# Attention-to-experts handover reordered, ring banks shared longer, first weight load split, last activation residual moved to another engine

A Trainium2 kernel in raw Bass, reviewed for correctness before it was run.

## The reference

~~~python
import numpy as np
import jax
import jax.numpy as jnp
def _softmax(x, axis=-1):
    return jax.nn.softmax(x, axis=axis)
def _gelu(x):
    return jax.nn.gelu(x, approximate=True)
def _silu(x):
    return jax.nn.silu(x)
def _sigmoid(x):
    return jax.nn.sigmoid(x)
def _layernorm(x, axis=-1, eps=1e-05):
    m = jnp.mean(x, axis=axis, keepdims=True)
    v = jnp.var(x, axis=axis, keepdims=True)
    return (x - m) / jnp.sqrt(v + eps)
def _scatter_add(tgt, idx, src, axis=0):
    return tgt.at[idx].add(src)
def _segment_sum(src, seg, n):
    return jax.ops.segment_sum(src, seg, n)
kernel_name = 'mk_vit_tower_d1_tok_img1024_r4_8557c3'
def setup_inputs(seed: int=0):
    np.random.seed(seed)
    _w = jnp.asarray
    def _rec_inputs():
        import jax
        import jax.numpy as jnp
        _rk = jax.random.key(seed)
        x = -0.000222058 + 0.999998 * jax.random.normal(jax.random.fold_in(_rk, 1), (64, 3, 64, 64), jnp.float32)
        return x
    x = _rec_inputs()
    def _L0_tok_setup():
        import jax, jax.numpy as jnp
        import numpy as np
        IMG, PS, C, OUT = (64, 16, 3, 256)
        NP = IMG // PS
        IN_FEAT = C * PS * PS
        key = jax.random.key(seed)
        k1, k2, k3, k4 = jax.random.split(key, 4)
        x = jax.random.normal(k1, (128, C, IMG, IMG), dtype=jnp.float32)
        W = jax.random.normal(k2, (OUT, IN_FEAT), dtype=jnp.float32) / np.sqrt(IN_FEAT)
        b = jax.random.normal(k3, (OUT,), dtype=jnp.float32) * 0.01
        pos_emb = jax.random.normal(k4, (NP * NP, OUT), dtype=jnp.float32)
        return {'x': x, 'W': W, 'b': b, 'pos_emb': pos_emb}
    _L0_tok_all = _L0_tok_setup()
    _L0_tok_in = {k: v for k, v in _L0_tok_all.items() if k in ('W', 'b', 'pos_emb')}
    del _L0_tok_all
    def _L0_attn_setup():
        import jax, jax.numpy as jnp
        import numpy as np
        N_HEADS = 16
        LN_EPS = 1e-05
        def _rope_tables(T, d_head, dtype):
            i = jnp.arange(1, d_head // 2 + 1, dtype=dtype)
            thetas = jnp.repeat(1000.0 ** (-2.0 * i / d_head), 2)
            pos = jnp.arange(1, T + 1, dtype=dtype)
            args = pos[:, None] * thetas[None, :]
            return (jnp.sin(args), jnp.cos(args))
        def _apply_rope(x, sin, cos):
            x_odd = x[..., ::2]
            x_even = x[..., 1::2]
            x_sin = jnp.stack([-x_even, x_odd], axis=-1).reshape(x.shape)
            return x * cos + x_sin * sin
        key = jax.random.key(seed)
        k1, k2, k3 = jax.random.split(key, 3)
        B, T, C = (2, 512, 256)
        x = jax.random.normal(k1, (B, T, C), dtype=jnp.float32)
        w_in = jax.random.normal(k2, (3 * C, C), dtype=jnp.float32) * 0.02
        w_out = jax.random.normal(k3, (C, C), dtype=jnp.float32) * 0.02
        ln_gamma = jnp.ones((C,), dtype=jnp.float32)
        ln_beta = jnp.zeros((C,), dtype=jnp.float32)
        return {'x': x, 'w_in': w_in, 'w_out': w_out, 'ln_gamma': ln_gamma, 'ln_beta': ln_beta}
    _L0_attn_all = _L0_attn_setup()
    _L0_attn_in = {k: v for k, v in _L0_attn_all.items() if k in ('w_in', 'w_out', 'ln_gamma', 'ln_beta')}
    del _L0_attn_all
    def _L0_ffn_setup():
        import jax, jax.numpy as jnp
        import numpy as np
        SWIGLU_ALPHA = 1.702
        SWIGLU_LIMIT = 7.0
        TOP_K = 4
        key = jax.random.key(seed)
        k = jax.random.split(key, 5)
        B, S, D, E, I = (2, 256, 256, 8, 512)
        return {'hidden_states': jax.random.normal(k[0], (B, S, D), dtype=jnp.float32), 'router_weight': jax.random.normal(k[1], (E, D), dtype=jnp.float32) * 0.02, 'router_bias': jnp.zeros((E,), dtype=jnp.float32), 'gate_up_proj': jax.random.normal(k[2], (E, 2 * I, D), dtype=jnp.float32) * 0.02, 'gate_up_proj_bias': jnp.zeros((E, 2 * I), dtype=jnp.float32), 'down_proj': jax.random.normal(k[3], (E, D, I), dtype=jnp.float32) * 0.02, 'down_proj_bias': jnp.zeros((E, D), dtype=jnp.float32)}
    _L0_ffn_all = _L0_ffn_setup()
    _L0_ffn_in = {k: v for k, v in _L0_ffn_all.items() if k in ('router_weight', 'router_bias', 'gate_up_proj', 'gate_up_proj_bias', 'down_proj', 'down_proj_bias')}
    del _L0_ffn_all
    return {'x': x, 'L0_tok_W': _L0_tok_in['W'], 'L0_tok_b': _L0_tok_in['b'], 'L0_tok_pos_emb': _L0_tok_in['pos_emb'], 'L0_attn_w_in': _L0_attn_in['w_in'], 'L0_attn_w_out': _L0_attn_in['w_out'], 'L0_attn_ln_gamma': _L0_attn_in['ln_gamma'], 'L0_attn_ln_beta': _L0_attn_in['ln_beta'], 'L0_ffn_router_weight': _L0_ffn_in['router_weight'], 'L0_ffn_router_bias': _L0_ffn_in['router_bias'], 'L0_ffn_gate_up_proj': _L0_ffn_in['gate_up_proj'], 'L0_ffn_gate_up_proj_bias': _L0_ffn_in['gate_up_proj_bias'], 'L0_ffn_down_proj': _L0_ffn_in['down_proj'], 'L0_ffn_down_proj_bias': _L0_ffn_in['down_proj_bias']}
def reference(x, L0_tok_W, L0_tok_b, L0_tok_pos_emb, L0_attn_w_in, L0_attn_w_out, L0_attn_ln_gamma, L0_attn_ln_beta, L0_ffn_router_weight, L0_ffn_router_bias, L0_ffn_gate_up_proj, L0_ffn_gate_up_proj_bias, L0_ffn_down_proj, L0_ffn_down_proj_bias):
    import jax
    import jax.numpy as jnp
    def _L0_tok_ref(x, W, b, pos_emb):
        import jax, jax.numpy as jnp
        import numpy as np
        IMG, PS, C, OUT = (64, 16, 3, 256)
        NP = IMG // PS
        IN_FEAT = C * PS * PS
        B = x.shape[0]
        p = x.reshape(B, C, NP, PS, NP, PS).transpose(0, 1, 2, 4, 3, 5)
        p = p.transpose(0, 2, 3, 1, 4, 5)
        p = p.reshape(B, NP * NP, IN_FEAT)
        out = jnp.einsum('bnf,of->bno', p, W) + b + pos_emb
        return out
    def _L0_attn_ref(x, w_in, w_out, ln_gamma, ln_beta):
        import jax, jax.numpy as jnp
        import numpy as np
        N_HEADS = 16
        LN_EPS = 1e-05
        def _rope_tables(T, d_head, dtype):
            i = jnp.arange(1, d_head // 2 + 1, dtype=dtype)
            thetas = jnp.repeat(1000.0 ** (-2.0 * i / d_head), 2)
            pos = jnp.arange(1, T + 1, dtype=dtype)
            args = pos[:, None] * thetas[None, :]
            return (jnp.sin(args), jnp.cos(args))
        def _apply_rope(x, sin, cos):
            x_odd = x[..., ::2]
            x_even = x[..., 1::2]
            x_sin = jnp.stack([-x_even, x_odd], axis=-1).reshape(x.shape)
            return x * cos + x_sin * sin
        B, T, C = x.shape
        H = N_HEADS
        d_head = C // H
        scale = 1.0 / jnp.sqrt(jnp.asarray(d_head, dtype=x.dtype))
        qkv = jnp.einsum('btc,oc->bto', x, w_in)
        q, k, v = jnp.split(qkv, 3, axis=-1)
        q = q.reshape(B, T, H, d_head).transpose(0, 2, 1, 3)
        k = k.reshape(B, T, H, d_head).transpose(0, 2, 1, 3)
        v = v.reshape(B, T, H, d_head).transpose(0, 2, 1, 3)
        sin, cos = _rope_tables(T, d_head, x.dtype)
        q_rope = _apply_rope(q, sin, cos)
        k_rope = _apply_rope(k, sin, cos)
        att_num = jnp.exp(jnp.einsum('bhqd,bhkd->bhqk', q_rope, k_rope) * scale)
        att_den = jnp.sum(jnp.exp(jnp.einsum('bhqd,bhkd->bhqk', q, k) * scale), axis=-1, keepdims=True)
        att = att_num / att_den
        y = jnp.einsum('bhqk,bhkd->bhqd', att, v)
        y = y.transpose(0, 2, 1, 3).reshape(B, T, C)
        y = jnp.einsum('btc,oc->bto', y, w_out)
        h = y + x
        mu = jnp.mean(h, axis=-1, keepdims=True)
        var = jnp.var(h, axis=-1, keepdims=True)
        return (h - mu) / jnp.sqrt(var + LN_EPS) * ln_gamma + ln_beta
    def _L0_ffn_ref(hidden_states, router_weight, router_bias, gate_up_proj, gate_up_proj_bias, down_proj, down_proj_bias):
        import jax, jax.numpy as jnp
        import numpy as np
        SWIGLU_ALPHA = 1.702
        SWIGLU_LIMIT = 7.0
        TOP_K = 4
        B, S, D = hidden_states.shape
        E = router_weight.shape[0]
        x = hidden_states.reshape(-1, D)
        N = x.shape[0]
        logits = x @ router_weight.T + router_bias
        topk_logits, topk_idx = jax.lax.top_k(logits, TOP_K)
        topk_w = jax.nn.softmax(topk_logits.astype(jnp.float32), axis=-1)
        combine = jnp.zeros((N, E), dtype=jnp.float32)
        combine = combine.at[jnp.arange(N)[:, None], topk_idx].set(topk_w)
        gate_up = jnp.einsum('nd,ejd->nej', x, gate_up_proj) + gate_up_proj_bias
        gate, up = jnp.split(gate_up, 2, axis=-1)
        gate = jnp.minimum(gate, SWIGLU_LIMIT)
        up = jnp.clip(up, -SWIGLU_LIMIT, SWIGLU_LIMIT)
        act = (up + 1.0) * gate * jax.nn.sigmoid(SWIGLU_ALPHA * gate)
        out = jnp.einsum('nei,edi->ned', act, down_proj) + down_proj_bias
        y = jnp.einsum('ned,ne->nd', out, combine.astype(out.dtype))
        return y.reshape(B, S, D)
    h = _L0_tok_ref(x, L0_tok_W, L0_tok_b, L0_tok_pos_emb)
    h = h + _L0_attn_ref(_layernorm(h, axis=-1), L0_attn_w_in, L0_attn_w_out, L0_attn_ln_gamma, L0_attn_ln_beta)
    h = h + _L0_ffn_ref(_layernorm(h, axis=-1), L0_ffn_router_weight, L0_ffn_router_bias, L0_ffn_gate_up_proj, L0_ffn_gate_up_proj_bias, L0_ffn_down_proj, L0_ffn_down_proj_bias)
    return h
_drawn_inputs = setup_inputs
def setup_inputs(seed=0):
    import zlib
    import numpy as np
    out = dict(_drawn_inputs(seed))
    spreads = {'L0_attn_ln_gamma': (1.0, 0.2),
     'L0_attn_ln_beta': (0.0, 0.1),
     'L0_ffn_router_bias': (0.0, 0.758),
     'L0_ffn_gate_up_proj_bias': (0.0, 0.8),
     'L0_ffn_down_proj_bias': (0.0, 0.399)}
    factors = {'L0_tok_b': 7.697,
     'L0_attn_w_in': 5.359,
     'L0_attn_w_out': 5.183,
     'L0_ffn_router_weight': 2.945,
     'L0_ffn_gate_up_proj': 3.302,
     'L0_ffn_down_proj': 3.138}
    for name, (base, spread) in spreads.items():
        noise = np.random.default_rng([zlib.crc32(name.encode()), seed]).standard_normal(out[name].shape)
        drawn = base * np.exp(spread * noise) if base else spread * noise
        out[name] = jnp.asarray(drawn.astype(out[name].dtype))
    for name, factor in factors.items():
        out[name] = (out[name] * factor).astype(out[name].dtype)
    return out
~~~

## The kernel before

This version passed the check below.

Parts that the change does not touch are left out, as marked.

~~~python
from contextlib import ExitStack
import numpy as np
import concourse.bass as bass
from concourse import mybir
P = 128
ALU = mybir.AluOpType
ACT = mybir.ActivationFunctionType
AX = mybir.AxisListType.X
F32 = mybir.dt.float32
F32R = mybir.dt.float32r
BF16 = mybir.dt.bfloat16
IMAGES, CH, IMG, PS = 64, 3, 64, 16
GRID = IMG // PS
SEQ = GRID * GRID
TOK = IMAGES * SEQ
NT = TOK // P
HALF = TOK // 2
TPH = NT // 2
D = 256
DK = D // P
FEAT = CH * PS * PS
FK = FEAT // P
HEADS, DH = 16, 16
SCALE = 1.0 / 4.0
EXPERTS, INNER, TOPK = 8, 512, 4
IC = INNER // P
ALPHA, LIMIT = 1.702, 7.0
EPS = 1e-5
QKV = 5 * D
GU = DK * 2 * INNER
WCOLS = GU + IC * D
WROW = WCOLS + 2 * IC
PIECE = 512
PIECES = WCOLS // PIECE
GU_PIECES = GU // PIECE
C_ID, C_MASK, C_EVEN, C_ODD, C_COS, C_SIN, C_TRI = 0, 128, 160, 161, 162, 178, 194
C_COLS = C_TRI + EXPERTS * EXPERTS
def stages():
# ... lines 39 to 42 left out
    qq, kk = ("q", "qs"), ("k", "ks")
    order = [("tok", 0), ("tok", 1), ("norm1", 0), ("tok", 2), ("wsplit", 0), ("norm1", 1), ("x1T", 0), ("tok", 3),
             ("norm1", 2), ("x1T", 1), ("tok", 4), ("norm1", 3), ("x1T", 2), ("x1T", 3), ("wsplit", 1), ("tok", 5)]
    for c in range(DK):
        order += chunk(0, c, qq + kk)
    order += values(0)
    while_scores = {0: [("norm1", 4), ("norm1", 5)], 1: [("norm1", 6)], 2: [("norm1", 7)]}
    while_weights = {0: [("x1T", 4), ("tok", 6)], 1: [("x1T", 5), ("tok", 7), ("x1T", 6)],
# ... lines 51 to 53 left out
    before_mix = {5: [("logits", 0)], 6: [("split", 3), ("split", 4)]}
    for t in range(NT):
        if t == NT - 1:
            order += [("router", 0)]
        order += [("scores", t)]
        if t >= 2:
            order += [("spread3", t - 2)]
        if t >= 1:
            order += [("yT", t - 1)]
        order += while_scores.get(t, [])
        if t >= 2:
            order += [("norm3", t - 2)]
        order += [("mask", t)]
        if t >= 2:
            order += [("x2T", t - 2)]
        order += while_weights.get(t, [])
        if t >= 1:
            order += [("proj", t - 1)]
        order += [("den", t)] + before_mix.get(t, [])
        if t >= 1:
            order += [("norm2", t - 1)]
        order += [("mix", t)]
    last = NT - 1
    order += [("spread3", last - 1), ("step", 0), ("yT", last), ("norm3", last - 1), ("x2T", last - 1), ("proj", last),
              ("norm2", last), ("step", 1), ("spread3", last), ("norm3", last), ("step", 2), ("x2T", last),
              ("step", 3), ("logits", 1), ("step", 4), ("lgT", 1), ("router", 1), ("cTf", 1), ("cT", 1),
              ("step", 5), ("share1", 0), ("step", 6), ("step", 7)]
    return order
def tensor_stages(order):
    for late, step in (([("x2T", NT - 1)], 3), ([("cTf", 1), ("cT", 1)], 5)):
        order = [s for s in order if s not in late]
        at = order.index(("step", step)) + 1
        order = order[:at] + late + order[at:]
    return order
RELEASES = {"tok": 1, "x1T": 1, "q": 2, "qs": 1, "k": 2, "ks": 1, "v": 1, "yT": 1, "proj": 1, "x2T": 1, "logits": 1,
            "lgT": 1, "cT": 1, "cTf": 1, "mix": 4, "out": 1}
RING = 4
LAG = 3
def build(nc, A_x, A_wtok, A_tokb, A_pos, A_wqkv, A_wo, A_gamma, A_beta, A_rw, A_rb, A_wffn, A_bdown, A_const,
          A_sel, out):
    order = stages()
    pe_order = tensor_stages(order)
    sums = [s for s in order if s[0] in ("qs", "ks")]
    jobs = [s for s in pe_order if s[0] in RELEASES]
    overlapped = {s for s in pe_order[pe_order.index(("step", 0)):] if s[0] in RELEASES}
    outputs = [("out", t) for t in range(NT)]
    number = {job: n for n, job in enumerate(jobs + outputs)}
    place, through, before, total = {}, {}, {}, [0] * RING
    turn = 0
    def put(job, used):
        place[job] = used
        before[job] = {b: total[b] for b in used}
        for b in used:
            total[b] += RELEASES[job[0]] // len(used)
        through[job] = {b: total[b] for b in used}
    for job in jobs:
        if job[0] == "mix":
            put(job, [0, 1, 2, 3])
        elif job in overlapped:
            put(job, [RING - 1])
        else:
            put(job, [turn % RING])
            turn += 1
    experts_from = list(total)
    for job in outputs:
        put(job, [2 if job[1] < TPH else job[1] % RING])
    with ExitStack() as ctx:
        def sb(name, shape, dt=F32):
            return ctx.enter_context(nc.sbuf_tensor(name, shape, dt))
        def sem(name):
            return ctx.enter_context(nc.semaphore(name))
        banks = [ctx.enter_context(nc.psum_tensor(f"bank{i}", [P, 512], F32)) for i in range(RING)]
        scores = ctx.enter_context(nc.psum_tensor("scores", [P, 4, 512], F32))
        gate_ps, up_ps = [scores[:, 0, :], scores[:, 1, :]], [scores[:, 2, :], scores[:, 3, :]]
        y_ps = [banks[0], banks[1]]
        share_ps = [banks[2], banks[3]]
        const = sb("const", [P, C_COLS])
        ident = const[:, C_ID:C_ID + P]
        even, odd = const[:, C_EVEN:C_EVEN + 1], const[:, C_ODD:C_ODD + 1]
# ... lines 133 to 144 left out
        raw = [sb(f"raw{i}", [P, WROW]) for i in range(2)]
        patches = raw[0][:, 0:4 * FK * P].rearrange("p (b k n) -> p b k n", b=4, k=FK)
        bias = [sb(f"bias{i}", [P, 2 * IC]) for i in range(2)]
        whi = [sb(f"whi{i}", [P, WCOLS], F32R) for i in range(2)]
        wlo = [sb(f"wlo{i}", [P, WCOLS], F32R) for i in range(2)]
        xh = sb("xh", [P, DK, TOK], F32R)
        xl = sb("xl", [P, DK, TOK], F32R)
        h = sb("h", [P, NT, D])
        x1 = sb("x1", [P, NT, D])
        yacc = sb("yacc", [P, DK, TOK])
        wtok = yacc[:, :, 0:FK * D // DK].rearrange("p c (k n) -> p c k n", n=D)
# ... lines 156 to 165 left out
        wql = halves[:, DK * QKV:2 * DK * QKV].rearrange("p (c n) -> p c n", c=DK)
        ah = halves[:, 0:2048].rearrange("p (b n) -> p b n", b=4)
        al = halves[:, 2048:4096].rearrange("p (b n) -> p b n", b=4)
        work = sb("work", [P, 10 * 512])
        wk = work[:, :].rearrange("p (s b n) -> p s b n", s=5, b=2)
        gate, tanh, up, act = wk[:, 0], wk[:, 1], wk[:, 2], wk[:, 3]
        e_sb = work[:, 0:2048].rearrange("p (b i y n) -> p b i y n", b=2, i=4, y=2)
        p_sb = work[:, 2048:3072].rearrange("p (b i n) -> p b i n", b=2, i=4)
# ... lines 174 to 178 left out
        rden = sb("rden", [P, 2, HEADS])
        stat = sb("stat", [P, 3, NT, 6])
        mv = sb("mv", [P, 3, NT, 2])
        ve = sb("ve", [P, 3, NT, 1])
        rstd = sb("rstd", [P, 3, NT, 1])
        power = sb("power", [P, 1])
        offset = sb("offset", [P, 2 * IC])
        lg = sb("lg", [P, NT, EXPERTS])
        lmax = sb("lmax", [P, NT])
        ex = sb("ex", [P, NT, EXPERTS])
        above, equal = (a[:, 0:TPH * EXPERTS * EXPERTS] for a in (pos, tokb))
        rank = sb("rank", [P, NT, EXPERTS])
        comb = sb("comb", [P, NT, EXPERTS])
        rest = sb("rest", [P, NT, EXPERTS])
        parts = sb("parts", [P, NT, 3, EXPERTS], BF16)
        cT = sb("cT", [P, TOK], BF16)
        flat_x1 = x1[0:EXPERTS].rearrange("p t n -> p (t n)")
        cTf = [flat_x1[:, 0:HALF], flat_x1[:, 3 * HALF:4 * HALF]]
        lgT = [flat_x1[:, HALF:2 * HALF], flat_x1[:, 2 * HALF:3 * HALF]]
        wtok_in, const_in, rows_in, wqkv_in, small_in = (sem(n) for n in ("wtok_in", "const_in", "rows_in",
                                                                         "wqkv_in", "small_in"))
        patch_in = [sem(f"patch_in{i}") for i in range(4)]
        raw_in = [sem(f"raw_in{i}") for i in range(2)]
        ready = sem("ring_ready")
        free = [sem(f"ring_free{i}") for i in range(RING)]
        chain, pchain, cz_ready = sem("dve_chain"), sem("pool_chain"), sem("cz_ready")
        wqh_ready, rwh_ready, rwl_ready = sem("wqh_ready"), sem("rwh_ready"), sem("rwl_ready")
        wql_ready = [sem(f"wql_ready{i}") for i in range(DK)]
        share_ready, zeroed = sem("share_ready"), sem("zeroed")
        identb_ready = sem("identb_ready")
        var_ready = [sem(f"var_ready{i}") for i in range(3)]
        rstd_ready = [sem(f"rstd_ready{i}") for i in range(3)]
        x1_ready, xhi_ready, x2_ready, x2hi_ready = sem("x1_ready"), sem("xhi_ready"), sem("x2_ready"), sem("x2hi_ready")
        roped = sem("roped")
        scored, exped, p_ready, den_ready = sem("scored"), sem("exped"), sem("p_ready"), sem("den_ready")
        plain_ready, zn_ready, h1_ready = sem("plain_ready"), sem("zn_ready"), sem("h1_ready")
        lsub_ready, ex_ready = sem("lsub_ready"), sem("ex_ready")
        comb_ready, parts_ready = sem("comb_ready"), sem("parts_ready")
        whi_ready, wlo_ready, bias_ready = sem("whi_ready"), sem("wlo_ready"), sem("bias_ready")
        gu_ready, gate_done, up_done, tanh_done = sem("gu_ready"), sem("gate_done"), sem("up_done"), sem("tanh_done")
        s_done, m_done, a_done = sem("s_done"), sem("m_done"), sem("a_done")
        ah_ready, al_ready, down_done, y_added = sem("ah_ready"), sem("al_ready"), sem("down_done"), sem("y_added")
        out_done = sem("out_done")
        def bank(job):
            return banks[place[job][0]]
        def arrived(eng, job):
            eng.wait_ge(ready, number[job] + 1)
        def freed(job):
            return free[place[job][0]]
        def taken(eng, job):
            for b in place[job]:
                eng.wait_ge(free[b], through[job][b])
        block = ctx.enter_context(nc.Block())
        @block.sync
        def _(sp):
            sp.dma_start(wtok, A_wtok.rearrange("p (c k) n -> p c k n", c=DK)).then_inc(wtok_in, 16)
            sp.dma_start(patches[:, 0], A_x[0]).then_inc(patch_in[0], 16)
            sp.dma_start(patches[:, 1], A_x[1]).then_inc(patch_in[1], 16)
            sp.dma_start(pos[:], A_pos).then_inc(rows_in, 16)
            sp.dma_start(tokb[:], A_tokb.partition_broadcast(P)).then_inc(rows_in, 16)
            sp.dma_start(const[:], A_const).then_inc(const_in, 16)
            sp.dma_start(patches[:, 2], A_x[2]).then_inc(patch_in[2], 16)
            sp.dma_start(raw[1][:, 0:DK * QKV], A_wqkv).then_inc(wqkv_in, 16)
            sp.dma_start(patches[:, 3], A_x[3]).then_inc(patch_in[3], 16)
            for dst, src in ((rw, A_rw), (gamma, A_gamma.partition_broadcast(P)), (beta, A_beta.partition_broadcast(P)),
                             (rb, A_rb.partition_broadcast(P)), (wo, A_wo), (bdown, A_bdown), (sel, A_sel)):
                sp.dma_start(dst[:], src).then_inc(small_in, 16)
            for t in range(4, NT):
                arrived(sp, ("tok", t - 4))
                sp.dma_start(patches[:, t % 4], A_x[t]).then_inc(patch_in[t % 4], 16)
            arrived(sp, ("tok", NT - 1))
            sp.dma_start(raw[0][:], A_wffn[0]).then_inc(raw_in[0], 16)
            for k in range(DK):
                sp.wait_ge(wql_ready[k], 1)
            sp.wait_ge(scored, TPH)
            sp.dma_start(raw[1][:], A_wffn[1]).then_inc(raw_in[1], 16)
            with sp.Fori(1, EXPERTS // 2) as it:
                for i in range(2):
                    sp.wait_ge(wlo_ready, it * (2 * PIECES) + (i - 1) * PIECES)
                    sp.dma_start(raw[i][:], A_wffn[bass.ds(it * 2 + i, 1)].rearrange("e p n -> (e p) n"))\
                        .then_inc(raw_in[i], 16)
            for t in range(NT):
                taken(sp, ("out", t))
                sp.dma_start(out[t * P:(t + 1) * P, :], h[:, t]).then_inc(out_done, 16)
            sp.wait_ge(out_done, 16 * NT)
        PER = 2 * 2 * IC
        LAST = EXPERTS // 2 - 1
        FIRST = sum(kind == "step" for kind, _ in order)
        def loop(eng, step, output):
            with eng.Fori(0, LAST) as it:
                for p in range(FIRST, FIRST + PER):
                    step(it, p)
            for p in range(FIRST, PER + IC):
                step(LAST, p)
                if p >= PER:
                    output(p - PER)
            for t in range(IC, NT):
                output(t)
        def no_output(t):
            pass
        def beyond(it, p):
            return isinstance(it, int) and (it == LAST and p >= PER or it == 0 and p < 0)
        def begins(it, p, slots):
# ... lines 282 to 288 left out
        def _(pe):
# ... lines 290 to 313 left out
            def down(it, p):
# ... lines 315 to 323 left out
                if biased:
                    taken(pe, ("cTf", p // IC))
                pe.wait_ge(al_ready, it * PER + p + 1)
                for c in range(DK):
                    if m == 0 and not begins(it, p, 1):
                        pe.wait_ge(y_added, it * (PER // IC * DK) + (p // IC - 1) * DK + c + 1)
                    if biased:
                        nc.tensor.matmul(y_ps[c][:], bdown[:, c * P:(c + 1) * P], cTf[p // IC], start=True, stop=False)
                    col = GU + m * D + c * P
                    last = split_product(y_ps[c][:], whi[e][:, col:col + P], wlo[e][:, col:col + P],
                                         ah[:, s], al[:, s], m == 0 and not biased, m == IC - 1)
                last.then_inc(down_done, 1)
            def share(it, unit):
                half = unit % 2
                if not begins(it, unit, 2):
                    pe.wait_ge(a_done, it * PER + (unit - 1) * IC)
                nc.tensor.matmul(share_ps[half][:], sel[:, bass.ds(it * 2 + unit // 2, 1)].rearrange("p e n -> p (e n)"),
                                 cT[:, half * HALF:(half + 1) * HALF], start=True, stop=True).then_inc(share_ready, 1)
            def step(it, p):
                if not beyond(it, p):
                    gate_up(it, p)
                if p % IC == 2 and p > IC and not beyond(it, p + IC):
                    share(it, p // IC + 1)
                if not beyond(it, p - LAG):
                    down(it, p - LAG)
            def output(t):
                job = ("out", t)
                claim(job)
                if t == 0:
                    pe.wait_ge(a_done, EXPERTS * 2 * IC - IC)
                    pe.wait_ge(y_added, EXPERTS * 2 * DK - DK)
                if t == TPH:
                    pe.wait_ge(a_done, EXPERTS * 2 * IC)
                    pe.wait_ge(y_added, EXPERTS * 2 * DK)
                for c in range(DK):
                    last = nc.tensor.transpose(bank(job)[:, c * P:(c + 1) * P], yacc[:, c, t * P:(t + 1) * P], ident)
                last.then_inc(ready, 1)
            for kind, at in pe_order:
                job = (kind, at)
                if kind in RELEASES:
                    claim(job)
                if kind == "tok":
                    if at == 0:
                        pe.wait_ge(wtok_in, 16)
                    pe.wait_ge(patch_in[at % 4], 16 * (at // 4 + 1))
                    for k in range(FK):
                        last = nc.tensor.matmul(bank(job)[:, 0:D], patches[:, at % 4, k, :], wtok[:, k // 3, k % 3, :],
                                                start=(k == 0), stop=(k == FK - 1))
                    last.then_inc(ready, 1)
                elif kind in ("x1T", "x2T", "yT"):
                    if kind == "x1T":
                        pe.wait_ge(x1_ready, at + 1)
                        src = x1[:, at]
                        if at == 0:
                            pe.wait_ge(const_in, 16)
                    elif kind == "x2T":
                        pe.wait_ge(x2_ready, at + 1)
                        src = x2[:, at % 2]
                    else:
                        taken(pe, ("mix", at))
                        src = yn[:, at % 2]
                    for c in range(DK):
                        last = nc.tensor.transpose(bank(job)[:, c * P:(c + 1) * P], src[:, c * P:(c + 1) * P], ident)
                    last.then_inc(ready, 1)
                elif kind in ("q", "qs", "k", "ks"):
                    half, c = at
                    if kind == "q" and c == 0:
                        if half == 0:
                            pe.wait_ge(wqh_ready, DK)
                            for k in range(DK):
                                pe.wait_ge(wql_ready[k], 1)
                        for t in range(half * TPH, half * TPH + TPH):
                            taken(pe, ("x1T", t))
                    col = ("q", "qs", "k", "ks").index(kind) * D + c * P
                    for k in range(DK):
                        last = split_product(bank(job)[:], wqh[:, k, col:col + P], wql[:, k, col:col + P],
# ... lines 400 to 443 left out
                elif kind == "proj":
                    if at == 0:
                        pe.wait_ge(small_in, 16 * 7)
                    taken(pe, ("yT", at))
                    for c in range(DK):
# ... lines 449 to 451 left out
                elif kind == "logits":
# ... lines 453 to 455 left out
                    for t in range(at * TPH, at * TPH + TPH):
                        taken(pe, ("x2T", t))
                    for k in range(DK):
                        cols = slice(at * HALF, (at + 1) * HALF)
# ... lines 460 to 462 left out
                elif kind == "lgT":
                    taken(pe, ("logits", at))
                    for i in range(TPH):
                        last = nc.tensor.transpose(bank(job)[:, i * EXPERTS:(i + 1) * EXPERTS],
# ... lines 467 to 471 left out
                        pe.wait_ge(identb_ready, 1)
                    for i in range(TPH):
                        last = nc.tensor.transpose(bank(job)[:].bitcast(BF16)[0:3 * EXPERTS, i * P:(i + 1) * P],
                                                   parts[:, at * TPH + i].rearrange("p a b -> p (a b)"), identb[:])
                    last.then_inc(ready, 1)
                elif kind == "cTf":
                    pe.wait_ge(comb_ready, at + 1)
                    for i in range(TPH):
                        last = nc.tensor.transpose(bank(job)[0:EXPERTS, i * P:(i + 1) * P],
                                                   comb[:, at * TPH + i], ident)
                    last.then_inc(ready, 1)
                elif kind == "share1":
                    taken(pe, ("cT", 1))
                    pe.wait_ge(free[3], experts_from[3])
                    share(0, 1)
                elif kind == "step":
                    if at == 0:
                        pe.wait_ge(exped, NT)
                        taken(pe, ("cT", 0))
                        pe.wait_ge(cz_ready, 1)
                        pe.wait_ge(free[2], experts_from[2])
                        share(0, 0)
                    if at == IC:
                        for t in range(TPH, NT):
                            taken(pe, ("x2T", t))
                    step(0, at)
            loop(pe, step, output)
        @block.scalar
        def _(act_eng):
            def split_high(slot, k):
                nc.scalar.copy(whi[slot][:, k * PIECE:(k + 1) * PIECE],
                               raw[slot][:, k * PIECE:(k + 1) * PIECE]).then_inc(whi_ready, 1)
            def step(it, p):
                n, s = it * PER + p, p % 2
                if not beyond(it, p):
                    act_eng.wait_ge(gate_done, n + 1)
                    if not begins(it, p, 2):
                        act_eng.wait_ge(s_done, n - 1)
                    nc.scalar.activation(tanh[:, s], gate[:, s], ACT.Tanh, scale=ALPHA / 2).then_inc(tanh_done, 1)
                if not beyond(it, p - 1):
                    act_eng.wait_ge(a_done, n)
                    if not begins(it, p - 1, 4):
                        act_eng.wait_ge(down_done, n - 4)
                    nc.scalar.copy(ah[:, (p - 1) % 4], act[:, 1 - s]).then_inc(ah_ready, 1)
                piece = split_piece(it, p)
                if piece:
                    expert, slot, k = piece
                    if k == 0:
                        act_eng.wait_ge(raw_in[slot], (it + (p // (2 * IC) + 1) // 2) * 16 + 16)
                        if not begins(it, p, 2 * IC):
                            act_eng.wait_ge(gu_ready, (expert - 1) * (2 * IC * 2))
                    if k == GU_PIECES and not begins(it, p, 2 * IC):
                        act_eng.wait_ge(down_done, (expert - 1) * (2 * IC))
                    split_high(slot, k)
            for kind, at in order:
                job = (kind, at)
                if kind == "wsplit":
                    if at == 0:
                        act_eng.wait_ge(wqkv_in, 16)
                    nc.scalar.copy(wqh[:, at], raw[1][:, at * QKV:(at + 1) * QKV]).then_inc(wqh_ready, 1)
                elif kind in ("x1T", "x2T"):
                    arrived(act_eng, job)
                    nc.scalar.copy(xh[:, :, at * P:(at + 1) * P],
# ... lines 535 to 540 left out
                elif kind == "k":
                    half, c = at
                    arrived(act_eng, job)
                    if c == 0 and half == 0:
                        act_eng.wait_ge(const_in, 16)
                    nc.scalar.activation(kz[half][:, c, 0], bank(job)[:], ACT.Copy, scale=even)
                    nc.scalar.activation(kz[half][:, c, 1], bank(job)[:], ACT.Copy, scale=odd)\
# ... lines 548 to 566 left out
                elif kind == "split":
                    if at == 0:
                        act_eng.wait_ge(const_in, 16)
                        nc.scalar.copy(identb[:], ident).then_inc(identb_ready, 1)
                        act_eng.wait_ge(small_in, 16 * 7)
                        nc.scalar.copy(rwh[:], rw[:]).then_inc(rwh_ready, 1)
                        act_eng.wait_ge(raw_in[0], 16)
# ... lines 574 to 584 left out
                elif kind == "cT":
                    arrived(act_eng, job)
                    act_eng.wait_ge(cz_ready, 1)
                    nc.scalar.copy(cT[0:3 * EXPERTS, at * HALF:(at + 1) * HALF],
                                   bank(job)[:].bitcast(BF16)[0:3 * EXPERTS, 0:HALF]).then_inc(freed(job), 1)
                elif kind == "step":
                    step(0, at)
            loop(act_eng, step, no_output)
        @block.gpsimd
        def _(pool):
# ... lines 595 to 599 left out
            def split_low(slot, k):
                cols = slice(k * PIECE, (k + 1) * PIECE)
                nc.gpsimd.tensor_tensor(wlo[slot][:, cols], raw[slot][:, cols], whi[slot][:, cols].bitcast(F32),
                                        ALU.subtract).then_inc(wlo_ready, 1)
            def split_bias(slot):
                nc.gpsimd.tensor_tensor(bias[slot][:], raw[slot][:, WCOLS:WROW], offset[:], ALU.add)\
                    .then_inc(bias_ready, 1)
            def root(i, t):
                pool.wait_ge(var_ready[i], t + 1)
                nc.gpsimd.tensor_tensor(rstd[:, i, t], ve[:, i, t], power[:], ALU.pow).then_inc(rstd_ready[i], 1)
            def step(it, p):
                n = it * PER + p
                piece = split_piece(it, p)
                if piece:
                    expert, slot, k = piece
                    pool.wait_ge(whi_ready, expert * PIECES + k + 1)
                    if k == 0:
                        if not begins(it, p, 2 * IC):
                            pool.wait_ge(up_done, (expert - 1) * (2 * IC))
                        split_bias(slot)
                    split_low(slot, k)
                if not beyond(it, p - 1):
                    pool.wait_ge(ah_ready, n)
                    nc.gpsimd.tensor_tensor(al[:, (p - 1) % 4], act[:, (p - 1) % 2], ah[:, (p - 1) % 4].bitcast(F32),
                                            ALU.subtract).then_inc(al_ready, 1)
            nc.gpsimd.memset(power[:], -0.5)
            nc.gpsimd.memset(offset[:, 0:IC], 0.0)
            link(nc.gpsimd.memset(offset[:, IC:2 * IC], 1.0))
            nc.gpsimd.memset(cT[:], 0.0).then_inc(cz_ready, 1)
            for kind, at in order:
                if kind == "tok":
                    root(0, at)
                elif kind == "wsplit" and at == 0:
                    pool.wait_ge(wqh_ready, at + 1)
                    nc.gpsimd.tensor_tensor(wql[:, at], raw[1][:, at * QKV:(at + 1) * QKV], wqh[:, at].bitcast(F32),
                                            ALU.subtract).then_inc(wql_ready[at], 1)
                elif kind in ("qs", "ks"):
                    half, c = at
                    taken(pool, (kind[0], at))
                    taken(pool, (kind, at))
                    b = "qk".index(kind[0])
                    if half and kind == "ks" and c == 0:
                        pool.wait_ge(scored, TPH)
                    if kind == "qs":
# ... lines 644 to 649 left out
                elif kind == "mask":
                    pool.wait_ge(exped, at + 1)
                    if at == 0:
                        pool.wait_ge(const_in, 16)
                    plain = e_sb[:, at % 2, :, 1].rearrange("p i (g n) -> p i g n", n=32)
                    same = const[:, C_MASK:C_MASK + 32].unsqueeze(1).unsqueeze(1).broadcast_to([P, 4, 4, 32])
                    nc.gpsimd.tensor_tensor(plain, plain, same, ALU.mult).then_inc(plain_ready, 1)
                elif kind == "proj":
                    root(1, at)
                elif kind == "norm2":
# ... lines 660 to 674 left out
                elif kind == "step":
                    if at == 0:
                        pool.wait_ge(scored, NT)
                        nc.gpsimd.memset(yacc[:], 0.0).then_inc(zeroed, 1)
                    step(0, at)
            loop(pool, step, no_output)
        @block.vector
        def _(dve):
# ... lines 683 to 696 left out
            def route(at):
# ... lines 698 to 702 left out
                nc.vector.tensor_tensor(x, l, m.unsqueeze(2).broadcast_to([P, TPH, EXPERTS]),
                                        ALU.subtract).then_inc(lsub_ready, 1)
                grid = [P, TPH, EXPERTS, EXPERTS]
                other, own = l.unsqueeze(2).broadcast_to(grid), l.unsqueeze(3).broadcast_to(grid)
# ... lines 707 to 739 left out
            def step(it, p):
                n, s, f = it * PER + p, p % 2, (p - 1) % 2
                if p % IC == LAG and not beyond(it, p - IC):
                    add_up(it, p // IC - 1)
                now, then = not beyond(it, p), not beyond(it, p - 1)
                b, m = bias[(p // (2 * IC)) % 2], p % IC
                if now:
                    if p % (2 * IC) == 0:
                        dve.wait_ge(bias_ready, it * 2 + p // (2 * IC) + 1)
                    dve.wait_ge(gu_ready, n * 2 + 1)
                    nc.vector.tensor_scalar(gate[:, s], gate_ps[s], b[:, m:m + 1], LIMIT, ALU.add, ALU.min)\
                        .then_inc(gate_done, 1)
                if then:
                    dve.wait_ge(s_done, n)
                    nc.vector.scalar_tensor_tensor(out=up[:, f], in0=up[:, f], scalar=1.0 - LIMIT, in1=gate[:, f],
                                                   op0=ALU.max, op1=ALU.mult).then_inc(m_done, 1)
                if now:
                    dve.wait_ge(gu_ready, n * 2 + 2)
                    if not begins(it, p, 2):
                        dve.wait_ge(a_done, n - 1)
                    nc.vector.tensor_scalar(up[:, s], up_ps[s], b[:, IC + m:IC + m + 1], LIMIT + 1, ALU.add,
                                            ALU.min).then_inc(up_done, 1)
                if then:
                    dve.wait_ge(m_done, n)
                    if not begins(it, p - 1, 2):
                        dve.wait_ge(al_ready, n - 2)
                    unit = (p - 1) // IC
                    dve.wait_ge(share_ready, it * (PER // IC) + unit + 1)
                    nc.vector.tensor_tensor(act[:, f], up[:, f], share_ps[unit % 2][:], ALU.mult).then_inc(a_done, 1)
                if now:
                    dve.wait_ge(tanh_done, n + 1)
                    nc.vector.scalar_tensor_tensor(out=gate[:, s], in0=tanh[:, s], scalar=1.0, in1=gate[:, s],
                                                   op0=ALU.add, op1=ALU.mult).then_inc(s_done, 1)
            def output(t):
                job = ("out", t)
                arrived(dve, job)
                nc.vector.tensor_tensor(h[:, t], bank(job)[:, 0:D], h[:, t], ALU.add).then_inc(freed(job), 1)
            dve.wait_ge(rows_in, 16 * 2)
            link(nc.vector.tensor_tensor(pos[:], pos[:], tokb[:], ALU.add))
            for kind, at in order:
                job = (kind, at)
                if kind == "tok":
                    arrived(dve, job)
                    nc.vector.tensor_tensor(h[:, at], bank(job)[:, 0:D], pos[:], ALU.add).then_inc(freed(job), 1)
                    taken(dve, job)
                    spread(0, at, h[:, at])
                elif kind == "norm1":
                    normal(0, at, x1[:, at], h[:, at]).then_inc(x1_ready, 1)
                elif kind == "wsplit" and at == 1:
                    dve.wait_ge(wqh_ready, at + 1)
                    nc.vector.tensor_tensor(wql[:, at], raw[1][:, at * QKV:(at + 1) * QKV], wqh[:, at].bitcast(F32),
                                            ALU.subtract).then_inc(wql_ready[at], 1)
                elif kind in ("x1T", "x2T"):
                    dve.wait_ge(xhi_ready if kind == "x1T" else x2hi_ready, at + 1)
                    cols = slice(at * P, (at + 1) * P)
                    nc.vector.tensor_tensor(xl[:, :, cols], bank(job)[:, 0:D].rearrange("p (c n) -> p c n", c=DK),
                                            xh[:, :, cols].bitcast(F32), ALU.subtract).then_inc(freed(job), 1)
                elif kind in ("q", "qs", "k", "ks"):
                    half, c = at
                    if kind == "q" and half == 0 and c == 0:
                        dve.wait_ge(const_in, 16)
                    arrived(dve, job)
                    if kind in "qk":
                        dve.wait_ge(freed(job), through[job][place[job][0]] - 1)
                    earlier = [n for n, s in enumerate(sums[0:sums.index((kind[0] + "s", at))]) if s[0][0] == kind[0]]
                    if earlier:
                        dve.wait_ge(roped, earlier[-1] + 1)
                    dst = (ropes if kind[1:] else ropec)[:, "qk".index(kind[0])]
                    nc.vector.tensor_tensor(dst.rearrange("p (b s) -> p b s", s=SEQ),
                                            bank(job)[:].rearrange("p (b s) -> p b s", s=SEQ),
# ... lines 810 to 855 left out
                elif kind == "lgT":
                    if at == 0:
                        dve.wait_ge(small_in, 16 * 7)
                    arrived(dve, job)
                    nc.vector.tensor_tensor(lg[:, at * TPH:(at + 1) * TPH],
# ... lines 861 to 870 left out
def constants():
# ... lines 872 to 881 left out
    c[:, C_COS:C_COS + SEQ] = np.tile(np.cos(args).T, (P // DH, 1))
    c[:, C_SIN:C_SIN + SEQ] = np.tile((np.sin(args) * sign).T, (P // DH, 1))
# ... lines 884 to 886 left out
def kernel(x, L0_tok_W, L0_tok_b, L0_tok_pos_emb, L0_attn_w_in, L0_attn_w_out, L0_attn_ln_gamma, L0_attn_ln_beta,
# ... lines 888 to 912 left out
    arrays = {
        "x": x, "wtok": rows(np.asarray(L0_tok_W).T, FK), "tokb": np.asarray(L0_tok_b),
        "pos": np.tile(np.asarray(L0_tok_pos_emb), (P // SEQ, 1)), "wqkv": wqkv, "wo": rows(wo, DK), "gamma": np.asarray(L0_attn_ln_gamma),
# ... lines 916 to 921 left out
    args = [nc.dram_tensor(f"in_{n}", a.shape, mybir.dt.from_np(a.dtype), kind="ExternalInput").ap()
            for n, a in arrays.items()]
    out = nc.dram_tensor("out", [TOK, D], F32, kind="ExternalOutput").ap()
# ... lines 925 to 928 left out
~~~

## The change

The change shortens the start, the handover from attention to the expert loop, and the tail. The token weights load in two halves so that the first matmuls start earlier. The first gate/up product no longer waits behind the first routing-share matmul, and three late attention jobs may use banks 0, 1 and 3 until the down projections need banks 0 and 1. At the end, the last low half of the activation is computed on VectorE instead of on the slower GpSimd.

~~~diff
--- before.py
+++ after.py
@@ -73,9 +73,9 @@
         if t >= 1:
             order += [("norm2", t - 1)]
         order += [("mix", t)]
     last = NT - 1
-    order += [("spread3", last - 1), ("step", 0), ("yT", last), ("norm3", last - 1), ("x2T", last - 1), ("proj", last),
+    order += [("spread3", last - 1), ("norm3", last - 1), ("step", 0), ("yT", last), ("x2T", last - 1), ("proj", last),
               ("norm2", last), ("step", 1), ("spread3", last), ("norm3", last), ("step", 2), ("x2T", last),
               ("step", 3), ("logits", 1), ("step", 4), ("lgT", 1), ("router", 1), ("cTf", 1), ("cT", 1),
               ("step", 5), ("share1", 0), ("step", 6), ("step", 7)]
     return order
@@ -94,9 +94,9 @@
     order = stages()
     pe_order = tensor_stages(order)
     sums = [s for s in order if s[0] in ("qs", "ks")]
     jobs = [s for s in pe_order if s[0] in RELEASES]
-    overlapped = {s for s in pe_order[pe_order.index(("step", 0)):] if s[0] in RELEASES}
+    shared = {p: {s for s in pe_order[pe_order.index(("step", p)):] if s[0] in RELEASES} for p in (0, LAG)}
     outputs = [("out", t) for t in range(NT)]
     number = {job: n for n, job in enumerate(jobs + outputs)}
     place, through, before, total = {}, {}, {}, [0] * RING
     turn = 0
@@ -108,10 +108,13 @@
         through[job] = {b: total[b] for b in used}
     for job in jobs:
         if job[0] == "mix":
             put(job, [0, 1, 2, 3])
-        elif job in overlapped:
+        elif job in shared[LAG]:
             put(job, [RING - 1])
+        elif job in shared[0]:
+            put(job, [(0, 1, RING - 1)[turn % 3]])
+            turn += 1
         else:
             put(job, [turn % RING])
             turn += 1
     experts_from = list(total)
@@ -194,10 +197,10 @@
         cT = sb("cT", [P, TOK], BF16)
         flat_x1 = x1[0:EXPERTS].rearrange("p t n -> p (t n)")
         cTf = [flat_x1[:, 0:HALF], flat_x1[:, 3 * HALF:4 * HALF]]
         lgT = [flat_x1[:, HALF:2 * HALF], flat_x1[:, 2 * HALF:3 * HALF]]
-        wtok_in, const_in, rows_in, wqkv_in, small_in = (sem(n) for n in ("wtok_in", "const_in", "rows_in",
-                                                                         "wqkv_in", "small_in"))
+        const_in, rows_in, wqkv_in, small_in = (sem(n) for n in ("const_in", "rows_in", "wqkv_in", "small_in"))
+        wtok_in = [sem(f"wtok_in{c}") for c in range(DK)]
         patch_in = [sem(f"patch_in{i}") for i in range(4)]
         raw_in = [sem(f"raw_in{i}") for i in range(2)]
         ready = sem("ring_ready")
         free = [sem(f"ring_free{i}") for i in range(RING)]
@@ -230,10 +233,11 @@
                 eng.wait_ge(free[b], through[job][b])
         block = ctx.enter_context(nc.Block())
         @block.sync
         def _(sp):
-            sp.dma_start(wtok, A_wtok.rearrange("p (c k) n -> p c k n", c=DK)).then_inc(wtok_in, 16)
             sp.dma_start(patches[:, 0], A_x[0]).then_inc(patch_in[0], 16)
+            for c in range(DK):
+                sp.dma_start(wtok[:, c], A_wtok[:, c * FK // DK:(c + 1) * FK // DK]).then_inc(wtok_in[c], 16)
             sp.dma_start(patches[:, 1], A_x[1]).then_inc(patch_in[1], 16)
             sp.dma_start(pos[:], A_pos).then_inc(rows_in, 16)
             sp.dma_start(tokb[:], A_tokb.partition_broadcast(P)).then_inc(rows_in, 16)
             sp.dma_start(const[:], A_const).then_inc(const_in, 16)
@@ -362,12 +366,12 @@
                 job = (kind, at)
                 if kind in RELEASES:
                     claim(job)
                 if kind == "tok":
-                    if at == 0:
-                        pe.wait_ge(wtok_in, 16)
                     pe.wait_ge(patch_in[at % 4], 16 * (at // 4 + 1))
                     for k in range(FK):
+                        if at == 0 and k % (FK // DK) == 0:
+                            pe.wait_ge(wtok_in[k // (FK // DK)], 16)
                         last = nc.tensor.matmul(bank(job)[:, 0:D], patches[:, at % 4, k, :], wtok[:, k // 3, k % 3, :],
                                                 start=(k == 0), stop=(k == FK - 1))
                     last.then_inc(ready, 1)
                 elif kind in ("x1T", "x2T", "yT"):
@@ -486,16 +490,17 @@
                     share(0, 1)
                 elif kind == "step":
                     if at == 0:
                         pe.wait_ge(exped, NT)
+                    if at == IC:
+                        for t in range(TPH, NT):
+                            taken(pe, ("x2T", t))
+                    step(0, at)
+                    if at == 0:
                         taken(pe, ("cT", 0))
                         pe.wait_ge(cz_ready, 1)
                         pe.wait_ge(free[2], experts_from[2])
                         share(0, 0)
-                    if at == IC:
-                        for t in range(TPH, NT):
-                            taken(pe, ("x2T", t))
-                    step(0, at)
             loop(pe, step, output)
         @block.scalar
         def _(act_eng):
             def split_high(slot, k):
@@ -617,9 +622,9 @@
                         if not begins(it, p, 2 * IC):
                             pool.wait_ge(up_done, (expert - 1) * (2 * IC))
                         split_bias(slot)
                     split_low(slot, k)
-                if not beyond(it, p - 1):
+                if not beyond(it, p - 1) and not beyond(it, p):
                     pool.wait_ge(ah_ready, n)
                     nc.gpsimd.tensor_tensor(al[:, (p - 1) % 4], act[:, (p - 1) % 2], ah[:, (p - 1) % 4].bitcast(F32),
                                             ALU.subtract).then_inc(al_ready, 1)
             nc.gpsimd.memset(power[:], -0.5)
@@ -765,8 +770,12 @@
                         dve.wait_ge(al_ready, n - 2)
                     unit = (p - 1) // IC
                     dve.wait_ge(share_ready, it * (PER // IC) + unit + 1)
                     nc.vector.tensor_tensor(act[:, f], up[:, f], share_ps[unit % 2][:], ALU.mult).then_inc(a_done, 1)
+                if then and not now and it == LAST:
+                    dve.wait_ge(ah_ready, n)
+                    nc.vector.tensor_tensor(al[:, (p - 1) % 4], act[:, f], ah[:, (p - 1) % 4].bitcast(F32),
+                                            ALU.subtract).then_inc(al_ready, 1)
                 if now:
                     dve.wait_ge(tanh_done, n + 1)
                     nc.vector.scalar_tensor_tensor(out=gate[:, s], in0=tanh[:, s], scalar=1.0, in1=gate[:, s],
                                                    op0=ALU.add, op1=ALU.mult).then_inc(s_done, 1)
~~~

## The check

The check is the build for the chip, then a run in the instruction-level simulator with its race detector on. The run must end, and the outputs must be finite and agree with the reference within bounds. The ways it can end:

A. it passes
B. a data race: two accesses to the same memory (SBUF, PSUM or DRAM) that nothing orders, a PSUM bank conflict among them
C. a semaphore race: a wait that different increments can meet, or an increment or clear that is not ordered with a wait and can change what the wait sees
D. deadlock or hang: instructions wait on each other for ever, whether the build finds the cycle, the simulator stops, or the run times out
E. NaN or inf turns up in an output or on the way
F. wrong values: finite, but they differ from the reference by more than the check allows
G. a read of memory that was never written or still holds another tile's data, or an access out of bounds
H. the build refuses the kernel: no space, an operand or instruction that the hardware rules do not allow, or a check of the builder such as low-precision accumulation
I. the chip stops the program with an error

## The review, before the run

**Split weight load: safe.** `c * FK // DK` gives feature blocks 0–2 and 3–5. These match `wtok[:, k // 3, k % 3, :]`. Each half has its own semaphore, waited at k=0 and k=3 of tile 0. Later tiles follow in PE order.

**Ring placement: looks safe.**
- After `("step", 0)` and before `("step", LAG)` the PE order holds yT 7, x2T 6 and proj 7. They take three different banks of 0, 1 and 3. x2T 7, logits 1, lgT 1, cTf 1 and cT 1 stay on bank 3.
- Bank 2 gets none of these jobs, so `free[2] >= experts_from[2]` can still be met before them.
- `down(0, 0)` is the first expert write to banks 0 and 1, at step 3, and it waits `al_ready >= 1`. That chain runs back through ah and `a_done` to DVE step 1. DVE step 1 and ACT step 1 both follow the evacuations of those three jobs in program order.
- Outputs claim banks with the updated totals.

**norm3 6 before step 0: safe.** Its inputs come from spread3 6, and it needs no expert step. x2 slot 0 was last used by x2T 4, much earlier.

**share(0,0) after gate_up(0,0).** DVE needs `share_ready >= 1` only in step 1, so there is no cycle. `exped >= NT` still precedes the writes to `scores`. The overlay of up on `p_sb` is covered, because `gu_ready` follows mix 7 in PE order. One doubt remains. If the hidden den stage puts its result in `scores`, the old `free[2]` wait also ordered DVE's read of it before gate_up. The surrounding code treats `exped` as the only guard.

**The moved al residual: the place to trust least.**
- With `LAST = 3` and `PER = 16`, GpSimd now skips only p=16, so it makes `al_ready` increments 1 to 63. DVE makes the 64th under `then and not now and it == LAST`. The total is still 64. In the `Fori` body `now` is always true, so nothing extra is emitted there.
- Data for item 63 is ordered. `ah_ready >= 64` implies `a_done >= 64`. It also implies `down_done >= 60`, so al slot 3 is free.
- The increment is not ordered behind GpSimd's last one. Before it, DVE waits `al_ready >= n - 2`, which is 62, and then `ah_ready >= 64`.
- ACT's 64th ah copy waits only `a_done >= 64` and `down_done >= 60`. GpSimd's 63rd subtract starts at `ah_ready >= 63`. Nothing on the path to DVE's increment waits for that subtract to end.
- PE waits `al_ready >= it * PER + p + 1`. For `down(3, 14)` that is 63. The count 63 can be GpSimd's 63rd increment, or 62 from GpSimd plus DVE's one.
- In the second case PE reads al slot 2 while GpSimd may still be writing it. Before the change all increments came from one in-order producer, so the count named the item.
- Likely timing favours GpSimd. After `a_done` 63, DVE still has about three operations and an ACT copy to go through. The values would probably be right in the run, but an ordering check does not depend on that margin.
- Elsewhere the kernel avoids this. `wql_ready` is split per k because GpSimd produces one half and DVE the other. A wait for `al_ready >= 63` before DVE's increment, or a separate semaphore for the last item, would close it.

**Tail deadlock: none found.** ACT's ah 64 needs `down_done` 60, which PE reaches at step 14. PE output 0 needs `a_done` 60 and `y_added` 30, both produced before DVE's new wait. `down(3, 15)` waits for 64 and gets it.

**Numerics and operands: safe.** The residual is the same fp32 subtract into float32r that DVE already does for wql. Operands start at partition 0.

Chances: A 0.24, B 0.11, C 0.56, D 0.03, E 0.01, F 0.02, G 0.01, H 0.01, I 0.01.

Forecast: C

## The result

The version failed with a semaphore race.

~~~text
SemaphoreRace: DVE (I-4466) increments semaphore 161:al_ready from 63 to 64 and is not ordered after PE (I-2493)'s wait for it >= 63, which can be met by Pool (I-3325) (incremented it to 63) and also by this update: on hardware the wait may pass after either.
~~~

## The repair

A later version passed the same check. Against the failing version:

~~~diff
--- before.py
+++ after.py
@@ -201,19 +201,19 @@
         const_in, rows_in, wqkv_in, small_in = (sem(n) for n in ("const_in", "rows_in", "wqkv_in", "small_in"))
         wtok_in = [sem(f"wtok_in{c}") for c in range(DK)]
         patch_in = [sem(f"patch_in{i}") for i in range(4)]
         raw_in = [sem(f"raw_in{i}") for i in range(2)]
         ready = sem("ring_ready")
         free = [sem(f"ring_free{i}") for i in range(RING)]
         chain, pchain, cz_ready = sem("dve_chain"), sem("pool_chain"), sem("cz_ready")
         wqh_ready, rwh_ready, rwl_ready = sem("wqh_ready"), sem("rwh_ready"), sem("rwl_ready")
         wql_ready = [sem(f"wql_ready{i}") for i in range(DK)]
-        share_ready, zeroed = sem("share_ready"), sem("zeroed")
+        share_ready, zeroed, last_al_ready = sem("share_ready"), sem("zeroed"), sem("last_al_ready")
         identb_ready = sem("identb_ready")
         var_ready = [sem(f"var_ready{i}") for i in range(3)]
         rstd_ready = [sem(f"rstd_ready{i}") for i in range(3)]
         x1_ready, xhi_ready, x2_ready, x2hi_ready = sem("x1_ready"), sem("xhi_ready"), sem("x2_ready"), sem("x2hi_ready")
         roped = sem("roped")
         scored, exped, p_ready, den_ready = sem("scored"), sem("exped"), sem("p_ready"), sem("den_ready")
         plain_ready, zn_ready, h1_ready = sem("plain_ready"), sem("zn_ready"), sem("h1_ready")
         lsub_ready, ex_ready = sem("lsub_ready"), sem("ex_ready")
         comb_ready, parts_ready = sem("comb_ready"), sem("parts_ready")
@@ -321,19 +321,22 @@
                     n = (it * 2 + p // (2 * IC) + 1) * PIECES
                     pe.wait_ge(whi_ready, n)
                     pe.wait_ge(wlo_ready, n)
                 if begins(it, p, 1):
                     pe.wait_ge(free[0], experts_from[0])
                     pe.wait_ge(free[1], experts_from[1])
                 biased = m == 0 and begins(it, p, 2 * IC)
                 if biased:
                     taken(pe, ("cTf", p // IC))
-                pe.wait_ge(al_ready, it * PER + p + 1)
+                if beyond(it, p + 1):
+                    pe.wait_ge(last_al_ready, 1)
+                else:
+                    pe.wait_ge(al_ready, it * PER + p + 1)
                 for c in range(DK):
                     if m == 0 and not begins(it, p, 1):
                         pe.wait_ge(y_added, it * (PER // IC * DK) + (p // IC - 1) * DK + c + 1)
                     if biased:
                         nc.tensor.matmul(y_ps[c][:], bdown[:, c * P:(c + 1) * P], cTf[p // IC], start=True, stop=False)
                     col = GU + m * D + c * P
                     last = split_product(y_ps[c][:], whi[e][:, col:col + P], wlo[e][:, col:col + P],
                                          ah[:, s], al[:, s], m == 0 and not biased, m == IC - 1)
                 last.then_inc(down_done, 1)
@@ -768,19 +771,19 @@
                     dve.wait_ge(m_done, n)
                     if not begins(it, p - 1, 2):
                         dve.wait_ge(al_ready, n - 2)
                     unit = (p - 1) // IC
                     dve.wait_ge(share_ready, it * (PER // IC) + unit + 1)
                     nc.vector.tensor_tensor(act[:, f], up[:, f], share_ps[unit % 2][:], ALU.mult).then_inc(a_done, 1)
                 if then and not now and it == LAST:
                     dve.wait_ge(ah_ready, n)
                     nc.vector.tensor_tensor(al[:, (p - 1) % 4], act[:, f], ah[:, (p - 1) % 4].bitcast(F32),
-                                            ALU.subtract).then_inc(al_ready, 1)
+                                            ALU.subtract).then_inc(last_al_ready, 1)
                 if now:
                     dve.wait_ge(tanh_done, n + 1)
                     nc.vector.scalar_tensor_tensor(out=gate[:, s], in0=tanh[:, s], scalar=1.0, in1=gate[:, s],
                                                    op0=ALU.add, op1=ALU.mult).then_inc(s_done, 1)
             def output(t):
                 job = ("out", t)
                 arrived(dve, job)
                 nc.vector.tensor_tensor(h[:, t], bank(job)[:, 0:D], h[:, t], ALU.add).then_inc(freed(job), 1)
             dve.wait_ge(rows_in, 16 * 2)
~~~

## Which parts matter

Each of these was run through the same check:

- only the part of the repair at lines 210 to 210 (from `share_ready, zeroed = sem("share_ready"), sem("zeroed")`) of the failing version: failed with a semaphore race, as before
- the repair without its part at lines 330 to 330 (from `pe.wait_ge(al_ready, it * PER + p + 1)`) of the failing version: deadlocked ("DeadlockException: Deadlock detected! / simulate(): machine quiescent with 26 timeline(s) still parked — deadlock: /   core 0 I-115: parked on SemWait { wait: SyncWait { sync_type: semaphore, id: 115, ant_name: Some("ring_free2"), wait_mode: sem_ge_imm, wait_value: Some(29), wait_reg: None }, receive_overhead_ns: 0 }")
- the repair without its part at lines 777 to 777 (from `ALU.subtract).then_inc(al_ready, 1)`) of the failing version: failed with a semaphore race, as before

## Why

**The fault.** `al_ready` counts finished low halves. Before the change only GpSimd raised it, one instruction after another, so a count of n meant that items 1 to n were finished. PE relies on this with `pe.wait_ge(al_ready, it * PER + p + 1)`.

The change gives the semaphore a second producer:

- GpSimd's condition becomes `if not beyond(it, p - 1) and not beyond(it, p):`. With `LAST` = 3 and `PER` = 16 it skips p = 16 in the last trip and makes 63 increments.
- VectorE makes one more, under `if then and not now and it == LAST:`, ending in `.then_inc(al_ready, 1)`.

The total is still 64, but the order is no longer fixed.

**The arithmetic.** At p = 16 of the last trip n = 64. Before its increment VectorE waits `al_ready` >= n - 2 = 62 and `ah_ready` >= 64. ScalarE's 64th copy waits `a_done` >= 64 and `down_done` >= 60. None of these waits covers GpSimd's 63rd subtract.

`down(3, 14)` on PE waits for 3 * 16 + 14 + 1 = 63. That value is reached by GpSimd's 63rd increment, or by 62 from GpSimd plus VectorE's one. In the second case PE could read `al` slot 2 while GpSimd is still writing it.

In the run Pool did bring the count to 63 and VectorE took it to 64. The report objects because VectorE's update "is not ordered after PE (I-2493)'s wait for it >= 63", so "on hardware the wait may pass after either".

**The repair.** It has three parts that work together:

- `last_al_ready` is a new semaphore. Declaring it alone failed with the same race.
- VectorE's last subtract increments it. With this left out the race remained, since VectorE still raised `al_ready`.
- PE waits on it when `beyond(it, p + 1)`, which among the items `down` handles is only p = 15 of the last trip. With this left out the run deadlocked.

That deadlock follows from the counts. In PE's code the waiter is `down(3, 15)` in step 18, and `output(2)` comes after it. The wait still asks `al_ready` for 64, but only GpSimd raises it now, to 63. PE never reaches `output(2)`, so bank 2 is not released for it. The printed line shows a wait on `ring_free2`. That fits SP's `taken(sp, ("out", t))`, though the line does not name the engine.

This is a cure and does not merely quiet the checker. `al_ready` again has one in-order producer, so 63 can only mean GpSimd's 63rd subtract. `last_al_ready` has one increment and one wait.

**Unrelated lines.** The split weight load, the new ring placement, the moved `norm3` and the later `share(0, 0)` are untouched by the repair, and the repaired version passed.

**Not settled.** Making VectorE wait for `al_ready` >= 63 before its increment would also fix the order of the counts. It was not run, and the message does not show whether the race detector would accept it. No run shows wrong values.

## On a chip

It could do harm on a chip: if VectorE's increment overtakes GpSimd's 63rd, PE can multiply with a low half still being written and give slightly wrong sums without an error, because nothing in the code's waits excludes that order. The likely timing favours GpSimd, since VectorE has three more operations and an ACT copy to get through, but the Trainium skill's "SBUF — State Buffer" page says that a VectorE instruction with two SBUF inputs can block a GpSimd instruction that reads SBUF, so the margin is not guaranteed. This rests on the code and that page; no chip run is shown.

## The review in hindsight

The review named the fault and chose the right letter. The deciding step was to stop at a matching total of 64 and ask which increments can make each count: "The count 63 can be GpSimd's 63rd increment, or 62 from GpSimd plus DVE's one." It reached this by listing what VectorE's increment waits for and noting that "Nothing on the path to DVE's increment waits for that subtract to end." The tool reported exactly that wait and those two increments.

It also set the likely timing aside, on the ground that an ordering check does not depend on a margin. The run agrees: the increments arrived in the intended order and the version still failed.

One point is untested rather than wrong. It said that a wait for `al_ready >= 63` before VectorE's increment "would close it", on the same footing as a separate semaphore. Only the separate semaphore was run. The other would order the counts, but whether the detector accepts it is not shown.

## What to carry to other kernels

When one item of a counted stream moves to another engine, a matching total is not enough: for every wait value, list which increments can reach it. If nothing orders the new producer behind the old one's last increment, one remedy is a semaphore of its own for that item. Move both the increment and the matching wait, since moving only the increment deadlocked here and moving only the wait left the race. Check too that the consumer still waits on the old semaphore for the earlier items, which the new one does not count, as PE does here for 63 in `down(3, 14)`. The Trainium skill's "DMA: Bandwidth & Descriptors" page gives the same arithmetic for two transfers in flight on one semaphore.
